# A change to a kernel

A Trainium2 kernel in Tile for eight cores. Each change is traced through the code before it is run; then its result is given, and at the end why.

## The inputs

From the reference program:

~~~python
kernel_name = 'mk_seq_postln_d1_jaxref_r4_2717a1'
~~~

The reference program's inputs, by name, type and shape, before any split over the cores:

~~~text
L0_attn_x: bfloat16 [16, 1024, 256]
L0_attn_Wq: bfloat16 [256, 256]
L0_attn_bq: bfloat16 [256]
L0_attn_Wk: bfloat16 [256, 256]
L0_attn_bk: bfloat16 [256]
L0_attn_Wv: bfloat16 [256, 256]
L0_attn_bv: bfloat16 [256]
L0_attn_Wo: bfloat16 [256, 256]
L0_attn_bo: bfloat16 [256]
L0_ffn_W1: bfloat16 [1024, 256]
L0_ffn_b1: bfloat16 [1024]
L0_ffn_W2: bfloat16 [256, 1024]
L0_ffn_b2: bfloat16 [256]
~~~

## The kernel

This version passes the check below.

~~~python
import math
import numpy as np
import ml_dtypes
import concourse.bass as bass
from concourse import mybir
BF = mybir.dt.bfloat16
F32 = mybir.dt.float32
AF = mybir.ActivationFunctionType
OP = mybir.AluOpType
AX = mybir.AxisListType
PSUM = bass.MemoryType.PSUM
B, S, D, H, HD, DFF = 2, 1024, 256, 16, 16, 1024
EPS_LN = 1e-5
EPS_Q = 1e-5
ALPHA = 1.3
VW = 32
def input_shard_spec():
    return {"L0_attn_x": (("core_a", "core_b", "hbm"), None, None)}
def _tables():
    inv = 1.0 / 10000.0 ** (np.arange(0, HD, 2, dtype=np.float32) / HD)
    fr = np.outer(np.arange(S, dtype=np.float32), inv.astype(np.float32))
    cos, sin = np.cos(fr), np.sin(fr)
    j = (np.arange(128) % HD) // 2
    sign = np.where(np.arange(128) % 2 == 0, -1.0, 1.0)
    ct = cos[:, j].T.astype(np.float32)
    st = (sin[:, j].T * sign[:, None]).astype(np.float32)
    tab = np.stack([ct.reshape(128, 2, 512), st.reshape(128, 2, 512)], axis=2)
    return np.ascontiguousarray(tab.reshape(128, 2048))
def _selectors():
    p = np.arange(128)
    r = p % 32
    sel = np.zeros((128, 8 + 256), np.float32)
    for par in range(2):
        own = (r // 16) == par
        slot = r == (16 if par == 0 else 0)
        sel[:, par * 4 + 0] = own
        sel[:, par * 4 + 1] = slot
        sel[:, par * 4 + 2] = ~slot
        for i in range(128):
            if own[i]:
                sel[i, 8 + par * 128 + (i // 32) * 32 + (16 if par == 0 else 0)] = -ALPHA / 256.0
    return sel
def kernel(tc, ins, outs):
    nc = tc.nc
    x_d = ins["L0_attn_x"]
    out_d = outs[0]
    bf = ml_dtypes.bfloat16
    idm_np = np.zeros((128, 256), np.float32)
    idm_np[:, 0:128] = np.eye(128)
    idm_np[np.arange(128) ^ 1, 128 + np.arange(128)] = 1.0
    idm_d = nc.inline_tensor(idm_np.astype(bf), name="c_idm")
    tab_d = nc.inline_tensor(_tables(), name="c_tab")
    sel_d = nc.inline_tensor(_selectors(), name="c_sel")
    import contextlib
    es = contextlib.ExitStack()
    with es:
        const = es.enter_context(tc.tile_pool(name="const", bufs=1))
        big = es.enter_context(tc.tile_pool(name="big", bufs=1))
        work = es.enter_context(tc.tile_pool(name="work", bufs=2))
        ptp = es.enter_context(tc.tile_pool(name="ptp", bufs=3))
        small = es.enter_context(tc.tile_pool(name="small", bufs=4))
        ps_s = es.enter_context(tc.tile_pool(name="ps_s", bufs=1, space=PSUM))
        ps_o = es.enter_context(tc.tile_pool(name="ps_o", bufs=1, space=PSUM))
        ps_m = es.enter_context(tc.tile_pool(name="ps_m", bufs=2, space=PSUM))
        idm = const.tile([128, 2, 128], BF, name="idm")
        nc.scalar.dma_start(out=idm[:], in_=idm_d[:, :].rearrange("p (r e) -> p r e", r=2))
        ident, swap = idm[:, 0, :], idm[:, 1, :]
        w_nat = {nm: work.tile([128, 2, D], BF, name=f"wn_{nm}", bufs=1) for nm in ("q", "k", "v", "o")}
        def load_w(eng, nm):
            eng.dma_start(out=w_nat[nm][:], in_=ins[f"L0_attn_W{nm}"][:, :].rearrange("(t p) d -> p t d", p=128))
        xs = [[big.tile([128, 4, D], BF, name=f"xs{b}{n}") for n in range(2)] for b in range(B)]
        def load_x(eng, b, n):
            eng.dma_start(out=xs[b][n][:], in_=x_d[b, n * 512:(n + 1) * 512, :].rearrange("(t p) d -> p t d", p=128))
        tab = [const.tile([128, 2, 512], F32, name=f"tab{n}") for n in range(2)]
        bcol = const.tile([128, 3, 2], BF, name="bcol")
        sel = const.tile([128, 8 + 256], F32, name="sel")
        load_w(nc.sync, "k")
        load_x(nc.sync, 0, 0)
        load_w(nc.scalar, "q")
        nc.scalar.dma_start(out=tab[0][:], in_=tab_d[:, 0:1024].rearrange("p (r s) -> p r s", r=2))
        for i, nm in ((0, "q"), (1, "k")):
            nc.gpsimd.dma_start(out=bcol[:, i, :], in_=ins[f"L0_attn_b{nm}"][:].rearrange("(m p) -> p m", p=128))
        load_x(nc.sync, 0, 1)
        nc.sync.dma_start(out=sel[:], in_=sel_d[:, :])
        nc.sync.dma_start(out=tab[1][:], in_=tab_d[:, 1024:2048].rearrange("p (r s) -> p r s", r=2))
        load_w(nc.sync, "v")
        load_w(nc.sync, "o")
        for n in range(2):
            load_x(nc.sync, 1, n)
        w1n = work.tile([128, 8, D], BF, name="w1n", bufs=1)
        nc.sync.dma_start(out=w1n[:], in_=ins["L0_ffn_W1"][:, :].rearrange("(t p) d -> p t d", p=128))
        w2n = work.tile([128, 2, DFF], BF, name="w2n", bufs=1)
        nc.sync.dma_start(out=w2n[:], in_=ins["L0_ffn_W2"][:, :].rearrange("(t p) f -> p t f", p=128))
        zeros = work.tile([128, 512], BF, name="rope0")
        nc.vector.memset(zeros[:], 0.0)
        warm = const.tile([128, 1], F32, name="warm")
        nc.vector.memset(warm[:], 0.0)
        nc.scalar.activation(out=warm[:], in_=warm[:], func=AF.Exp)
        ones_row = const.tile([1, 128], BF, name="ones_row")
        nc.gpsimd.memset(ones_row[:], 1.0)
        ones_sq = const.tile([128, 128], F32, name="ones_sq")
        nc.gpsimd.memset(ones_sq[:], 1.0)
        mhalf = const.tile([128, 2], F32, name="mhalf")
        nc.gpsimd.memset(mhalf[:], -0.5)
        V, kT, qT, xT = [], [], [], []
        for b in range(B):
            v_ = [big.tile([128, 2, H, VW], BF, name=f"V{b}{t}") for t in range(4)]
            for t in v_:
                nc.gpsimd.memset(t[:, :, :, HD + 1:VW], 0.0)
                nc.gpsimd.memset(t[:, :, :, HD:HD + 1], 1.0)
            V.append(v_)
            kT.append([[big.tile([128, 512], BF, name=f"kT{b}{g}{n}") for n in range(2)] for g in range(4)])
            qT.append([[big.tile([128, 512], BF, name=f"qT{b}{g}{n}") for n in range(2)] for g in range(4)])
            xT.append([big.tile([128, 2, 512], BF, name=f"xT{b}{n}") for n in range(2)])
        nc.gpsimd.dma_start(out=bcol[:, 2, :], in_=ins["L0_attn_bv"][:].rearrange("(m p) -> p m", p=128))
        b1c = const.tile([128, 8], BF, name="b1c")
        nc.gpsimd.dma_start(out=b1c[:], in_=ins["L0_ffn_b1"][:].rearrange("(m p) -> p m", p=128))
        rows = const.tile([1, 2, D], BF, name="rows")
        nc.gpsimd.dma_start(out=rows[:, 0, :], in_=ins["L0_attn_bo"][:].rearrange("(o d) -> o d", o=1))
        nc.gpsimd.dma_start(out=rows[:, 1, :], in_=ins["L0_ffn_b2"][:].rearrange("(o d) -> o d", o=1))
        def msb():
            return ps_m.tile([128, 512], F32, name="ms")
        def msbf(shape):
            return ps_m.tile(shape, BF, name="ms")
        def pro():
            turn[0] ^= 1
            return ps_s.tile([128, 3 - turn[0], 512], F32, name=f"sc{turn[0]}")
        def probf():
            turn[0] ^= 1
            return ps_s.tile([128, 3 - turn[0], 1024], BF, name=f"sc{turn[0]}")
        turn = [1]
        def heat(n):
            ps = ps_o.tile([128, 512], F32, name="acc")
            for _ in range(n):
                nc.tensor.matmul(ps[:], zeros[:, 0:128], zeros[:], start=True, stop=True)
        wT = {}
        for nm in ("q", "k"):
            wT[nm] = [const.tile([128, 2, 2, 128], BF, name=f"wT_{nm}{m}") for m in range(2)]
        def prep_qk(nm, m, early=False):
            w = w_nat[nm]
            t = wT[nm][m]
            ps = probf()[:, 0, 0:512] if early else msbf([128, 512])[:]
            for r in range(2):
                for c in range(2):
                    o = (r * 2 + c) * 128
                    nc.tensor.transpose(ps[:, o:o + 128], w[:, m, c * 128:(c + 1) * 128], idm[:, r, :])
            dst = t[:].rearrange("p r c e -> p (r c e)")
            if early:
                nc.scalar.copy(out=dst, in_=ps)
            else:
                nc.vector.tensor_copy(out=dst, in_=ps)
        def prep_plain(nm, eng=None):
            w = w_nat[nm]
            t = const.tile([128, 2, D], BF, name=f"wT_{nm}")
            ps = msbf([128, 2, D])
            for c in range(2):
                for et in range(2):
                    nc.tensor.transpose(ps[:, c, et * 128:(et + 1) * 128], w[:, et, c * 128:(c + 1) * 128], ident)
            if eng is nc.scalar:
                nc.scalar.copy(out=t[:], in_=ps[:])
            else:
                nc.vector.tensor_copy(out=t[:], in_=ps[:])
            wT[nm] = t
        def xt_piece(b, n, early=False):
            ps = probf()[:, 0:2, 0:512] if early else msbf([128, 2, 512])[:]
            for c in range(2):
                for t in range(4):
                    nc.tensor.transpose(ps[:, c, t * 128:(t + 1) * 128], xs[b][n][:, t, c * 128:(c + 1) * 128], ident)
            if early:
                nc.scalar.copy(out=xT[b][n][:, 0, :], in_=ps[:, 0, :])
                nc.vector.tensor_copy(out=xT[b][n][:, 1, :], in_=ps[:, 1, :])
            else:
                nc.vector.tensor_copy(out=xT[b][n][:], in_=ps)
        bias2 = const.tile([128, 2, 2, 2], F32, name="bias2")
        def prep_bias():
            ps = msb()
            for r in range(2):
                nc.tensor.matmul(ps[:, r * 4:r * 4 + 4], idm[:, r, :], bcol[:, 0:2, :].rearrange("p i m -> p (i m)"), start=True, stop=True)
            nc.vector.tensor_copy(out=bias2[:].rearrange("p i r m -> p r i m"), in_=ps[:, 0:8].rearrange("p (r i m) -> p r i m", r=2, i=2))
        bo_bc = const.tile([128, D], F32, name="bo_bc")
        b2_bc = const.tile([128, D], F32, name="b2_bc")
        def prep_rows():
            bvb = const.tile([128, 2, 128], BF, name="bvb")
            for c in range(2):
                nc.gpsimd.tensor_copy(out=bvb[:, c, :], in_=bcol[:, 2, c:c + 1].to_broadcast([128, 128]))
            yield 2
            ps = msb()
            for c in range(2):
                nc.tensor.matmul(ps[:, 0:D], bvb[:, c, :], wT["o"][:, c, :], start=(c == 0), stop=False)
            nc.tensor.matmul(ps[:, 0:D], ones_row[:], rows[:, 0, :], start=False, stop=True)
            nc.vector.tensor_copy(out=bo_bc[:], in_=ps[:, 0:D])
            yield 1
            ps = msb()
            nc.tensor.matmul(ps[:, 0:D], ones_row[:], rows[:, 1, :], start=True, stop=True)
            nc.vector.tensor_copy(out=b2_bc[:], in_=ps[:, 0:D])
            yield 1
        comp = {}
        def proj(b, nm, m, n, early=False):
            i = 0 if nm == "q" else 1
            cp = work.tile([128, 512], BF, name=f"cp_{nm}{m}{n}", bufs=1)
            comp[(b, nm, m, n)] = cp
            ab = []
            big_ps = pro() if early is True else None
            for r in range(2):
                ps = big_ps[:, r, :] if early is True else msb()[:]
                for c in range(2):
                    nc.tensor.matmul(ps, wT[nm][m][:, r, c, :], xT[b][n][:, c, :], start=(c == 0), stop=(c == 1))
                t = work.tile([128, 512], F32, name=f"rope{r}")
                nc.vector.scalar_tensor_tensor(out=t[:], in0=ps, scalar=bias2[:, i, r, m:m + 1], in1=tab[n][:, r, :], op0=OP.add, op1=OP.mult)
                ab.append(t)
                if r == 0:
                    yield 1
            eng = nc.vector if early else nc.gpsimd
            eng.tensor_tensor(out=cp[:], in0=ab[0][:], in1=ab[1][:], op=OP.add)
            yield 1
        def k_split(b, m, par, n):
            nc.vector.tensor_scalar(out=kT[b][m * 2 + par][n][:], in0=comp[(b, "k", m, n)][:], scalar1=sel[:, par * 4:par * 4 + 1], scalar2=sel[:, par * 4 + 1:par * 4 + 2], op0=OP.mult, op1=OP.add)
        wsel = {}
        def wsel_piece(b, m):
            ks = small.tile([128, 1], F32, name="ks")
            nc.vector.tensor_reduce(out=ks[:], in_=comp[(b, "k", m, 0)][:, 0:256], axis=AX.X, op=OP.add, apply_absolute_value=True)
            w = work.tile([128, 2, 128], BF, name=f"wsel{m}", bufs=1)
            nc.vector.tensor_scalar(out=w[:].rearrange("p a e -> p (a e)"), in0=sel[:, 8:264], scalar1=ks[:], scalar2=None, op0=OP.mult)
            wsel[(b, m)] = w
        absq = {}
        def abs_piece(b, m, n):
            aq = work.tile([128, 512], BF, name=f"aq{m}{n}", bufs=1)
            cq = comp[(b, "q", m, n)]
            nc.vector.scalar_tensor_tensor(out=aq[:], in0=cq[:], scalar=-1.0, in1=cq[:], op0=OP.mult, op1=OP.max)
            absq[(b, m, n)] = aq
        def q_split(b, m, par, n, early=False):
            ps = pro()[:, 0, :] if early else msb()[:]
            nc.tensor.matmul(ps, wsel[(b, m)][:, par, :], absq[(b, m, n)][:], start=True, stop=True)
            nc.vector.scalar_tensor_tensor(out=qT[b][m * 2 + par][n][:], in0=comp[(b, "q", m, n)][:], scalar=sel[:, par * 4 + 2:par * 4 + 3], in1=ps, op0=OP.mult, op1=OP.add)
        def v_piece(b, t2):
            ps = msb()
            for u in range(2):
                t = t2 * 2 + u
                for c in range(2):
                    nc.tensor.matmul(ps[:, u * D:(u + 1) * D], xT[b][t // 4][:, c, (t % 4) * 128:(t % 4 + 1) * 128], wT["v"][:, c, :], start=(c == 0), stop=(c == 1))
            nc.vector.tensor_copy(out=V[b][t2][:, :, :, 0:HD], in_=ps[:].rearrange("p (u h d) -> p u h d", u=2, d=HD))
        w1T = const.tile([128, 2, DFF], BF, name="w1T")
        w2T = const.tile([128, 8, D], BF, name="w2T")
        qw = {}
        def quant(src, n, nm):
            s = small.tile([128, 2], F32, name="gs")
            flat = src[:].rearrange("p a b -> p (a b)")
            for hf in range(2):
                nc.vector.tensor_reduce(out=s[:, hf:hf + 1], in_=flat[:, hf * 1024:(hf + 1) * 1024], axis=AX.X, op=OP.add, apply_absolute_value=True)
                yield 1
            ps = msb()
            nc.tensor.matmul(ps[:, 0:2], ones_sq[:], s[:], start=True, stop=True)
            th = const.tile([128, 4], F32, name=f"th_{nm}")
            nc.vector.tensor_reduce(out=th[:, 2:3], in_=ps[:, 0:2], axis=AX.X, op=OP.add)
            nc.vector.tensor_scalar(out=th[:, 0:1], in0=th[:, 2:3], scalar1=0.5 / n, scalar2=0.5 * EPS_Q, op0=OP.mult, op1=OP.add)
            nc.vector.tensor_scalar(out=th[:, 1:2], in0=th[:, 0:1], scalar1=-1.0, scalar2=None, op0=OP.mult)
            yield 1
            neg = work.tile([128, 2048], BF, name="qneg", bufs=1)
            q = work.tile(list(src.shape), BF, name=f"qw_{nm}", bufs=1)
            qf = q[:].rearrange("p a b -> p (a b)")
            nc.vector.tensor_scalar(out=neg[:], in0=flat, scalar1=th[:, 1:2], scalar2=None, op0=OP.is_lt)
            yield 1
            nc.vector.tensor_scalar(out=qf, in0=flat, scalar1=th[:, 0:1], scalar2=None, op0=OP.is_gt)
            yield 1
            nc.gpsimd.tensor_tensor(out=qf, in0=qf, in1=neg[:], op=OP.subtract)
            yield 1
            qw[nm] = q
        def late_prep():
            prep_plain("o")
            yield 1
            yield from prep_rows()
            yield from quant(w1n, 1024.0 * 256.0, "w1")
            yield from quant(w2n, 1024.0 * 256.0, "w2")
            for c in range(2):
                ps = msbf([128, DFF])
                for t in range(8):
                    nc.tensor.transpose(ps[:, t * 128:(t + 1) * 128], qw["w1"][:, t, c * 128:(c + 1) * 128], ident)
                nc.vector.tensor_copy(out=w1T[:, c, :], in_=ps[:])
                yield 1
            for hf in range(2):
                ps = msbf([128, 4, D])
                for f in range(4):
                    for dt_ in range(2):
                        ft = hf * 4 + f
                        nc.tensor.transpose(ps[:, f, dt_ * 128:(dt_ + 1) * 128], qw["w2"][:, dt_, ft * 128:(ft + 1) * 128], ident)
                nc.vector.tensor_copy(out=w2T[:, hf * 4:(hf + 1) * 4, :], in_=ps[:])
                yield 1
        chunks = [(0, 0, 512), (0, 512, 512), (1, 0, 512), (1, 512, 256), (1, 768, 128), (1, 896, 128)]
        steps, ends = [], []
        flow = []
        for ci, (b, q0, nq) in enumerate(chunks):
            flow += [(ci, g, kc, j) for g in range(4) for kc in range(8 * nq // 512) for j in range(4)]
            ends.append(len(flow))
        while sum(map(len, steps)) < len(flow):
            at = sum(map(len, steps))
            steps.append(flow[at:at + (2 if len(steps) % 2 else 3)])
        nsteps = len(steps)
        ends = [next(i for i in range(nsteps) if sum(map(len, steps[:i + 1])) >= e) for e in ends]
        rden = const.tile([128, len(chunks) * 4, 16], F32, name="rden")
        o_t, pts, acc = {}, {}, {}
        def scores(i):
            us = steps[i]
            ps = ps_s.tile([128, 3 - i % 2, 512], F32, name=f"sc{i % 2}")
            for kk in range(4):
                for a, (ci, g, kc, j) in enumerate(us):
                    b, q0, nq = chunks[ci]
                    kpu = 512 // nq
                    if kk >= kpu:
                        continue
                    kt = kc * kpu + kk
                    r = slice(32 * j, 32 * j + 32)
                    nc.tensor.matmul(
                        ps[:, a, kk * nq:(kk + 1) * nq], kT[b][g][kt // 4][r, (kt % 4) * 128:(kt % 4 + 1) * 128],
                        qT[b][g][q0 // 512][r, q0 % 512:q0 % 512 + nq], start=True, stop=True)
            pt = ptp.tile([128, 3 - i % 2, 512], BF, name=f"pt{i % 2}")
            nc.scalar.activation(out=pt[:, 0:len(us), :], in_=ps[:, 0:len(us), :], func=AF.Exp, scale=0.25)
            for a, u in enumerate(us):
                pts[u] = pt[:, a, :]
        def pv(u):
            ci, g, kc, j = u
            b, q0, nq = chunks[ci]
            kpu, nqt = 512 // nq, nq // 128
            pt = pts.pop(u)
            if kc == 0 and j == 0:
                acc[(ci, g)] = (ps_o.tile([128, nqt, 4, VW], F32, name="acc"), [])
            a, st = acc[(ci, g)]
            h = (g // 2) * 8 + 2 * j + g % 2
            for kk in range(kpu):
                kt = kc * kpu + kk
                for qt in range(nqt):
                    is_st = kt == 0 and j == 0 and qt == 0
                    col = kk * nq + qt * 128
                    ins_ = nc.tensor.matmul(
                        a[:, qt, j, :], pt[:, col:col + 128], V[b][kt // 2][:, kt % 2, h, :],
                        start=is_st, stop=(kt == 7 and j == 3 and qt == nqt - 1), skip_group_check=True)
                    if is_st:
                        st.append(ins_)
                    elif kt == 0:
                        tc.add_manual_dep(ins_.ins, st[0].ins.name, mybir.DependencyInfo(mybir.DependencyClass.NoSync, mybir.DependencyReason.DATA), reason="bank start")
            if kt == 7 and j == 3:
                if g == 0:
                    o_t[ci] = work.tile([128, nqt, D], BF, name="o_t")
                r = rden[:, ci * 4 + g, 0:4 * nqt].rearrange("p (a c) -> p a c", c=4)
                nc.vector.reciprocal(out=r, in_=a[:, :, :, HD])
                ov = o_t[ci][:].rearrange("p q (m j e d) -> p q m j e d", m=2, j=4, e=2)[:, :, g // 2, :, g % 2, :]
                nc.vector.tensor_tensor(out=ov, in0=a[:, :, :, 0:HD], in1=r.unsqueeze(3).to_broadcast([128, nqt, 4, HD]), op=OP.mult)
        def rstd_of(mv, n):
            r = small.tile([128, 2], F32, name="rstd")
            nc.gpsimd.tensor_scalar(out=r[:, 0:n], in0=mv[:, 0:n, 1], scalar1=EPS_LN, scalar2=None, op0=OP.add)
            nc.gpsimd.tensor_tensor(out=r[:, 0:n], in0=r[:, 0:n], in1=mhalf[:, 0:n], op=OP.pow)
            return r
        def tail(ci, last=False):
            b, q0, nq = chunks[ci]
            nqt = nq // 128
            pairs = [list(range(a, min(a + 2, nqt))) for a in range(0, nqt, 2)]
            o = o_t[ci]
            x_ = xs[b][q0 // 512]
            xb = work.tile([128, nqt, D], F32, name="xb", bufs=1)
            for qt in range(nqt):
                nc.gpsimd.tensor_tensor(out=xb[:, qt, :], in0=x_[:, q0 % 512 // 128 + qt, :], in1=bo_bc[:], op=OP.add)
            def transposed(src, nm):
                ps = msbf([128, 2, nq])
                for qt in range(nqt):
                    for c in range(2):
                        nc.tensor.transpose(ps[:, c, qt * 128:(qt + 1) * 128], src[:, qt, c * 128:(c + 1) * 128], ident)
                t = work.tile([128, 2, nq], BF, name=nm)
                nc.vector.tensor_copy(out=t[:], in_=ps[:])
                return t
            def norm(qts, t, mv, r, dst):
                for u, qt in enumerate(qts):
                    nc.vector.tensor_scalar(out=dst[:, qt, :], in0=t[:, u, :], scalar1=mv[:, u, 0:1], scalar2=r[:, u:u + 1], op0=OP.subtract, op1=OP.mult)
            def stats(ps, res, qts):
                n = len(qts)
                t = work.tile([128, 2, D], F32, name="t1")
                nc.vector.tensor_tensor(out=t[:, 0:n, :], in0=ps[:, 0:n * D].rearrange("p (u d) -> p u d", u=n), in1=res[:, qts[0]:qts[0] + n, :], op=OP.add)
                mv = small.tile([128, 2, 2], F32, name="mv")
                for u in range(n):
                    bs = small.tile([128, 6], F32, name="bs")
                    nc.vector.bn_stats(out=bs[:], in_=t[:, u, :])
                    nc.vector.bn_aggr(out=mv[:, u, :], in_=bs[:])
                return t, mv, rstd_of(mv, n)
            oT = transposed(o, "oT")
            yield 2
            x1 = work.tile([128, nqt, D], BF, name="x1")
            xr = work.tile([128, nqt, D], F32, name="xb", bufs=1)
            pend = []
            for qts in pairs:
                ps = msb()
                for u, qt in enumerate(qts):
                    for c in range(2):
                        nc.tensor.matmul(ps[:, u * D:(u + 1) * D], oT[:, c, qt * 128:(qt + 1) * 128], wT["o"][:, c, :], start=(c == 0), stop=(c == 1))
                pend.append((qts,) + stats(ps, xb, qts))
                yield 1 + (qts is pairs[-1])
            for qts, t, mv, r in pend:
                norm(qts, t, mv, r, x1)
                for qt in qts:
                    nc.gpsimd.tensor_tensor(out=xr[:, qt, :], in0=x1[:, qt, :], in1=b2_bc[:], op=OP.add)
                yield 1 + (qts is pairs[-1])
            x1T = transposed(x1, "x1T")
            yield 2
            hT = work.tile([128, 8, nq], BF, name="hT", bufs=1)
            fpb = 512 // nq
            for f0 in range(0, 8, fpb):
                ps = msb()
                for f in range(f0, f0 + fpb):
                    o_ = (f - f0) * nq
                    for c in range(2):
                        nc.tensor.matmul(ps[:, o_:o_ + nq], w1T[:, c, f * 128:(f + 1) * 128], x1T[:, c, :], start=(c == 0), stop=(c == 1))
                for f in range(f0, f0 + fpb):
                    o_ = (f - f0) * nq
                    if last and f0 >= 4:
                        nc.scalar.activation(out=hT[:, f, :], in_=ps[:, o_:o_ + nq], func=AF.Relu, bias=b1c[:, f:f + 1])
                    else:
                        nc.vector.tensor_scalar(out=hT[:, f, :], in0=ps[:, o_:o_ + nq], scalar1=b1c[:, f:f + 1], scalar2=0.0, op0=OP.add, op1=OP.max)
                yield 1 + f0 // (8 - fpb)
            ob = work.tile([128, nqt, D], BF, name="ob")
            pend = []
            for qts in pairs:
                ps = msb()
                n = 0
                for u, qt in enumerate(qts):
                    for f in range(8):
                        nc.tensor.matmul(ps[:, u * D:(u + 1) * D], hT[:, f, qt * 128:(qt + 1) * 128], w2T[:, f, :], start=(f == 0), stop=(f == 7))
                        n += 1
                        if n % 4 == 0 and n < 8 * len(qts):
                            yield 1
                pend.append((qts,) + stats(ps, xr, qts))
                yield 1 + (qts is pairs[-1])
            for qts, t, mv, r in pend:
                norm(qts, t, mv, r, ob)
            send(ci, ob)
            yield 1
        def send(ci, ob):
            b, q0, nq = chunks[ci]
            nqt = nq // 128
            ev = work.tile([128, 8, nqt, D], BF, name="ev", bufs=1)
            with tc.collective(replica_groups=[list(range(8))], shared_outs=[ev[:]], sems=1) as cc:
                (recv,) = cc.sems
                cc.remote_dma_broadcast_einops(ev[:].rearrange("p r t d -> p r (t d)"), ob[:].rearrange("p t d -> p (t d)"), remote_sem=recv, repeat="R p f -> S p R f")
                cc.wait_inc(recv, 16, acquire=[ev[:]])
            dst = out_d[:, :, :].rearrange("(r b) s d -> b r s d", b=2)[b][:, q0:q0 + nq, :].rearrange("r (t p) d -> p r t d", p=128)
            last = ci == len(chunks) - 1
            if nqt == 1:
                for hf in range(2):
                    (nc.scalar if last and hf else nc.sync).dma_start(out=dst[:, hf * 4:(hf + 1) * 4, 0, :], in_=ev[:, hf * 4:(hf + 1) * 4, 0, :])
            else:
                for r in range(8):
                    nc.sync.dma_start(out=dst[:, r], in_=ev[:, r, :, :])
        def drain(gen):
            for _ in gen:
                pass
        es.enter_context(tc.manual_schedule(engines={mybir.EngineType.PE, mybir.EngineType.Activation, mybir.EngineType.DVE}))
        heat(10)
        prep_qk("k", 0, early=True)
        prep_qk("q", 0, early=True)
        heat(3)
        xt_piece(0, 0, early=True)
        prep_bias()
        drain(proj(0, "k", 0, 0, early=True))
        drain(proj(0, "q", 0, 0, early=True))
        k_split(0, 0, 0, 0)
        wsel_piece(0, 0)
        abs_piece(0, 0, 0)
        q_split(0, 0, 0, 0, early=True)
        def rest0():
            b = 0
            prep_plain("v", nc.vector)
            xt_piece(b, 1)
            yield 0
            v_piece(b, 0)
            yield 1
            yield from proj(b, "k", 0, 1, early=2)
            v_piece(b, 1)
            yield 1
            k_split(b, 0, 0, 1)
            v_piece(b, 2)
            yield 1
            q_split(b, 0, 1, 0)
            k_split(b, 0, 1, 0)
            k_split(b, 0, 1, 1)
            yield 1
            v_piece(b, 3)
            yield 1
            prep_qk("k", 1)
            yield 1
            prep_qk("q", 1)
            yield 1
            yield from proj(b, "k", 1, 0)
            yield from proj(b, "q", 1, 0)
            wsel_piece(b, 1)
            yield from proj(b, "k", 1, 1)
            abs_piece(b, 1, 0)
            k_split(b, 1, 0, 0)
            k_split(b, 1, 1, 0)
            yield 2
            q_split(b, 1, 0, 0)
            yield 1
            q_split(b, 1, 1, 0)
            k_split(b, 1, 0, 1)
            k_split(b, 1, 1, 1)
            yield 1
            yield from proj(b, "q", 0, 1)
            yield from proj(b, "q", 1, 1)
            abs_piece(b, 0, 1)
            yield 1
            q_split(b, 0, 0, 1)
            abs_piece(b, 1, 1)
            yield 1
            q_split(b, 0, 1, 1)
            yield 1
            q_split(b, 1, 0, 1)
            yield 1
            q_split(b, 1, 1, 1)
            yield 1
        def batch(b):
            for n in range(2):
                xt_piece(b, n)
                yield 2
            for m in range(2):
                yield from proj(b, "k", m, 0)
                yield from proj(b, "k", m, 1)
                wsel_piece(b, m)
                yield from proj(b, "q", m, 0)
                k_split(b, m, 0, 0)
                k_split(b, m, 1, 0)
                yield from proj(b, "q", m, 1)
                k_split(b, m, 0, 1)
                k_split(b, m, 1, 1)
                abs_piece(b, m, 0)
                if m == 0:
                    for t2 in range(2):
                        v_piece(b, t2)
                        yield 1
                abs_piece(b, m, 1)
                if m == 0:
                    for t2 in range(2):
                        v_piece(b, t2 + 2)
                        yield 1
                else:
                    yield 2
                for n in range(2):
                    for par in range(2):
                        q_split(b, m, par, n)
                        yield 1
        todo = [(0, rest0), (0, late_prep), (0, lambda: batch(1))]
        todo += [(ends[c] + 3, lambda c=c: tail(c)) for c in range(len(chunks) - 1)]
        active = []
        def fill(i):
            while len(active) < 2 and todo and todo[0][0] <= i:
                active.append([todo.pop(0)[1](), 0])
            for ent in list(active):
                if ent[1] > i:
                    continue
                try:
                    ent[1] = i + next(ent[0])
                    if ent[1] == i:
                        ent[1] = i + next(ent[0])
                    return
                except StopIteration:
                    active.remove(ent)
        held = []
        scores(0)
        for i in range(nsteps):
            if i + 1 < nsteps:
                scores(i + 1)
            if i > 0:
                us = held + steps[i - 1]
                held = []
                for n, u in enumerate(us):
                    if u[2] == 0 and u[3] == 0 and n > 0:
                        held = us[n:]
                        break
                    pv(u)
            fill(i)
        for u in held + steps[-1]:
            pv(u)
        i = nsteps
        while todo or active:
            fill(i)
            i += 1
        drain(tail(len(chunks) - 1, last=True))
~~~

## The check

Each version is built for the chip and then run in the instruction-level simulator with its race detector on. The run must end, and the outputs must be finite and agree with the reference within bounds. A version can fail by a data race, a semaphore race, a deadlock, NaN or inf, wrong values, a read of memory that it has not written, or a refusal by the build. The simulator fills memory that was never written with NaN and refuses most reads of bytes that still belong to an earlier tile. Tile gives a tile its slot at its first write; tiles of one tag take their slots in the order in which the code first writes them, while other ready work may be reordered; a deadlock over slots is found when the kernel is built.

## Change 1, to the kernel above

~~~diff
--- before.py
+++ after.py
@@ -14,6 +14,7 @@
 EPS_Q = 1e-5
 ALPHA = 1.3
 VW = 32
+RATE = 0.82
 def input_shard_spec():
     return {"L0_attn_x": (("core_a", "core_b", "hbm"), None, None)}
 def _tables():
@@ -87,10 +88,11 @@
         load_w(nc.sync, "o")
         for n in range(2):
             load_x(nc.sync, 1, n)
-        w1n = work.tile([128, 8, D], BF, name="w1n", bufs=1)
-        nc.sync.dma_start(out=w1n[:], in_=ins["L0_ffn_W1"][:, :].rearrange("(t p) d -> p t d", p=128))
-        w2n = work.tile([128, 2, DFF], BF, name="w2n", bufs=1)
-        nc.sync.dma_start(out=w2n[:], in_=ins["L0_ffn_W2"][:, :].rearrange("(t p) f -> p t f", p=128))
+        ffw = work.tile([128, 5, 2048], BF, name="ev", bufs=1)
+        w1n = ffw[:, 0, :].rearrange("p (t d) -> p t d", d=D)
+        w2n = ffw[:, 1, :].rearrange("p (t d) -> p t d", d=DFF)
+        nc.sync.dma_start(out=w1n, in_=ins["L0_ffn_W1"][:, :].rearrange("(t p) d -> p t d", p=128))
+        nc.sync.dma_start(out=w2n, in_=ins["L0_ffn_W2"][:, :].rearrange("(t p) f -> p t f", p=128))
         zeros = work.tile([128, 512], BF, name="rope0")
         nc.vector.memset(zeros[:], 0.0)
         warm = const.tile([128, 1], F32, name="warm")
@@ -244,7 +246,7 @@
         qw = {}
         def quant(src, n, nm):
             s = small.tile([128, 2], F32, name="gs")
-            flat = src[:].rearrange("p a b -> p (a b)")
+            flat = ffw[:, src, :]
             for hf in range(2):
                 nc.vector.tensor_reduce(out=s[:, hf:hf + 1], in_=flat[:, hf * 1024:(hf + 1) * 1024], axis=AX.X, op=OP.add, apply_absolute_value=True)
                 yield 1
@@ -255,22 +257,21 @@
             nc.vector.tensor_scalar(out=th[:, 0:1], in0=th[:, 2:3], scalar1=0.5 / n, scalar2=0.5 * EPS_Q, op0=OP.mult, op1=OP.add)
             nc.vector.tensor_scalar(out=th[:, 1:2], in0=th[:, 0:1], scalar1=-1.0, scalar2=None, op0=OP.mult)
             yield 1
-            neg = work.tile([128, 2048], BF, name="qneg", bufs=1)
-            q = work.tile(list(src.shape), BF, name=f"qw_{nm}", bufs=1)
-            qf = q[:].rearrange("p a b -> p (a b)")
-            nc.vector.tensor_scalar(out=neg[:], in0=flat, scalar1=th[:, 1:2], scalar2=None, op0=OP.is_lt)
+            neg = ffw[:, 2, :]
+            qf = ffw[:, 3 + src, :]
+            nc.vector.tensor_scalar(out=neg, in0=flat, scalar1=th[:, 1:2], scalar2=None, op0=OP.is_lt)
             yield 1
             nc.vector.tensor_scalar(out=qf, in0=flat, scalar1=th[:, 0:1], scalar2=None, op0=OP.is_gt)
             yield 1
-            nc.gpsimd.tensor_tensor(out=qf, in0=qf, in1=neg[:], op=OP.subtract)
-            yield 1
-            qw[nm] = q
+            nc.gpsimd.tensor_tensor(out=qf, in0=qf, in1=neg, op=OP.subtract)
+            yield 1
+            qw[nm] = qf.rearrange("p (t d) -> p t d", d=D if src == 0 else DFF)
         def late_prep():
             prep_plain("o")
             yield 1
             yield from prep_rows()
-            yield from quant(w1n, 1024.0 * 256.0, "w1")
-            yield from quant(w2n, 1024.0 * 256.0, "w2")
+            yield from quant(0, 1024.0 * 256.0, "w1")
+            yield from quant(1, 1024.0 * 256.0, "w2")
             for c in range(2):
                 ps = msbf([128, DFF])
                 for t in range(8):
@@ -285,7 +286,7 @@
                         nc.tensor.transpose(ps[:, f, dt_ * 128:(dt_ + 1) * 128], qw["w2"][:, dt_, ft * 128:(ft + 1) * 128], ident)
                 nc.vector.tensor_copy(out=w2T[:, hf * 4:(hf + 1) * 4, :], in_=ps[:])
                 yield 1
-        chunks = [(0, 0, 512), (0, 512, 512), (1, 0, 512), (1, 512, 256), (1, 768, 128), (1, 896, 128)]
+        chunks = [(0, 0, 512), (0, 512, 512), (1, 0, 256), (1, 256, 256), (1, 512, 256), (1, 768, 128), (1, 896, 128)]
         steps, ends = [], []
         flow = []
         for ci, (b, q0, nq) in enumerate(chunks):
@@ -433,7 +434,7 @@
         def send(ci, ob):
             b, q0, nq = chunks[ci]
             nqt = nq // 128
-            ev = work.tile([128, 8, nqt, D], BF, name="ev", bufs=1)
+            ev = work.tile([128, 8, nqt, D], BF, name="ev" if nq > 128 else "evs", bufs=1 if nq > 128 else 2)
             with tc.collective(replica_groups=[list(range(8))], shared_outs=[ev[:]], sems=1) as cc:
                 (recv,) = cc.sems
                 cc.remote_dma_broadcast_einops(ev[:].rearrange("p r t d -> p r (t d)"), ob[:].rearrange("p t d -> p (t d)"), remote_sem=recv, repeat="R p f -> S p R f")
@@ -545,9 +546,14 @@
         todo = [(0, rest0), (0, late_prep), (0, lambda: batch(1))]
         todo += [(ends[c] + 3, lambda c=c: tail(c)) for c in range(len(chunks) - 1)]
         active = []
+        credit = [0.0]
+        count = {}
         def fill(i):
             while len(active) < 2 and todo and todo[0][0] <= i:
                 active.append([todo.pop(0)[1](), 0])
+            credit[0] = min(credit[0] + (1.0 if i < 24 or i >= nsteps - 14 else RATE), 2.0)
+            if credit[0] < 1.0:
+                return
             for ent in list(active):
                 if ent[1] > i:
                     continue
@@ -555,27 +561,31 @@
                     ent[1] = i + next(ent[0])
                     if ent[1] == i:
                         ent[1] = i + next(ent[0])
+                    credit[0] -= 1.0
+                    count[id(ent[0])] = count.get(id(ent[0]), 0) + 1
                     return
                 except StopIteration:
+                    print("DONE", i, count[id(ent[0])], len(todo))
                     active.remove(ent)
-        held = []
+        queue, done = [], []
         scores(0)
         for i in range(nsteps):
             if i + 1 < nsteps:
                 scores(i + 1)
             if i > 0:
-                us = held + steps[i - 1]
-                held = []
-                for n, u in enumerate(us):
-                    if u[2] == 0 and u[3] == 0 and n > 0:
-                        held = us[n:]
+                queue += [(i - 1, u) for u in steps[i - 1]]
+                while queue:
+                    at, u = queue[0]
+                    if u[2] == 0 and u[3] == 0 and i < at + 3 and any(v[1] != u[1] or v[0] != u[0] for _, v in done[-1:]):
                         break
+                    queue.pop(0)
+                    done.append((at, u))
                     pv(u)
             fill(i)
-        for u in held + steps[-1]:
+        for u in [u for _, u in queue] + steps[-1]:
             pv(u)
+        todo.append((0, lambda: tail(len(chunks) - 1, last=True)))
         i = nsteps
         while todo or active:
             fill(i)
             i += 1
-        drain(tail(len(chunks) - 1, last=True))
~~~

### Trace

1. The hunks in order.
 - `RATE = 0.82`: a new constant, read in `fill`.
 - `ffw` [128,5,2048] BF under tag "ev" replaces `w1n`, `w2n`, and (in `quant`) `qneg`, `qw_w1`, `qw_w2`.
 - `quant(src, ...)` takes index 0 or 1. `flat = ffw[:, src, :]`, neg is row 2, q is row 3+src.
 - `chunks`: (1,0,512) becomes (1,0,256) and (1,256,256), seven chunks in all.
 - `send`: tag "ev" for nq > 128, "evs" with two slots otherwise.
 - `fill`: a credit gate, a count and a print.
 - The `held` list becomes `queue`/`done`, which may hold a group start until `at + 3`.
 - The last tail moves into `todo`.

2. Space. Five tiles of 4096 B leave (20480 B). Tag "ev" grows from 16384 to 20480 B, "evs" adds 8192 B, and `rden` grows by 256 B. The total shrinks.

3. `ffw` contents. Are all rows written before they are read? Rows 0 and 1 come from the two sync DMAs, row 2 from the `is_lt` write, and rows 3 and 4 from `is_gt` and then the gpsimd subtract. Row 2 is reused by w2 after w1's subtract has read it, an ordering that Tile tracks. The views match: 8*256 = 2*1024 = 2048. The slot's next tile is chunk 0's `ev`, first written in `send`, after the transposes of `late_prep`. That closes.

4. The split chunks. For (1,256,256), `q0 % 512` = 256, so `qT` columns 256:512 are read. `x_` index is 2+qt, kc runs 0..3 and kpu = 2. In the tail fpb = 2, so f0 = 0,2,4,6. In bounds.

5. The pv queue. A unit of step s is popped by iteration s+3 at the latest: only a group start blocks, and only while `i < at + 3`. `scores(i+1)` reuses the pt slot of step i-5, popped by i-2. Three slots per parity suffice. A tail starts at `ends[c] + 3`, and its `fill` comes after the pops of that iteration, so `o_t` is complete. For the first group `done[-1:]` is empty, so it pops at once.

6. The pace of `fill` changes how the generators interleave on PE and DVE, whose program order `tc.manual_schedule` fixes. Does any interleaving need a slot whose release comes later on the same queue? Turn counts:
 - rest0: 27.
 - late_prep: 1 + 3 + 6 + 6 + 4 = 20.
 - batch: 2 + 16 + 13 = 31.
 - A 512 tail: oT 1, pairs 2, norms 2, x1T 1, FFN 8, final 8, norm and send 1 = 23.

 There are 512 units at 2.5 per step, so nsteps = 205. ends[0] = 50 and ends[1] = 102, so tail 0 may start at 53 and tail 1 at 105.

7. By hand through i = 54. Up to i = 23 every call spends one credit: rest0 turns 1–16 at 0–15, late_prep turn 1 at 16, rest0 17–23 at 17–23. Credit is 0. At 24 it is .82, no turn. rest0 turns 24–27 fall at 25–28. At 30 rest0 stops and late_prep takes turn 2 (credit .74). Batch turn 1 is at 31. late_prep turns 3–20 run from 32 to 53, with skips at 35, 40, 46, 51. At 54 late_prep stops and batch takes turn 2 (.42), due at 56.

8. Tail 0 against batch. At 55 tail 0 enters and takes turn 1 (.24). Batch turns 3–16 run from 56 to 72, skipping 57, 62, 68. At 73 the credit is 1.00 up to rounding. Whether the turn falls at 73 or 74, the credit after 74 is .82, so both cases meet. Batch turn 27 is at 86 and yields 2; tail 0 turn 2 is at 87; batch turns 28–31 are at 88, 89, 91, 92. Batch stops at 93 and tail 0 takes turn 3, yielding 2. Batch is ready before `scores(102)` at i = 101. The slow rate does not starve chunk 2's inputs.

9. Tail 0 alone. Turns 4, 5, 6, 7 fall at 95, 96, 98, 100, with the credit capped at 2.0. Turns 8–11 are at 101–104 (.28). At 105 tail 1 enters, but tail 0 stands first and takes turn 12 (.10). 106 is a skip (.92). Turn 13 is at 107 (.74) and turn 14 at 108 (.56). Turn 14 is f0 = 7, so `yield 1 + f0 // (8 - fpb)` gives 2: due at 110.

10. At 109 the credit is 1.38, tail 0 is not due, and tail 1 takes its first turn: `xb` adds and oT transposes. Does `xb` (one slot) block? It waits for tail 0's `xr`, read by the final stats adds on DVE. Those adds need no later gpsimd result, since `rstd` feeds only `norm`. No cycle there.

11. Final stage of tail 0: turns 15, 16 at 110, 111 (.02), skip 112, turns 17–20 at 113–116 (.12), skip 117, turn 21 at 118 (.76), turn 22 at 119 (.58). Turn 18 issued `stats` for the first pair and turn 22 for the second. Each writes `t = work.tile([128, 2, D], F32, name="t1")`, and `work` has bufs=2. Both "t1" slots are therefore held for the `pend` list. Turn 22 ends with `yield 1 + (qts is pairs[-1])` = 2, so tail 0 is due at 121.

12. At 120 the credit is 1.40 and tail 1 has been due since 111. It takes its second turn: the projection of its first pair and `stats(ps, xb, qts)`, whose DVE `tensor_tensor` is the first write of a third "t1" tile. That needs the slot of tail 0's first pair, released only after `norm(qts, t, mv, r, ob)` reads it. That `norm` is issued on DVE in turn 23, at i = 121, behind the waiting write. The DVE stream waits on its own later instruction, which is a cycle.

13. Was this spacing safe at one turn per step? Without the gate, batch ends at 79, tail 0's turn 22 falls at 104, and tail 1 takes its first turn at 105, the `xb` adds and oT transposes. Turn 23 follows at 106, before any `stats` of tail 1. The gate delays tail 0 by 15 steps while tail 1 may still start at 105, so tail 1 gets two turns inside it instead of one.

14. Margin. The fault needs tail 1 to be active at the gap after turn 14 and credit in both gaps. It enters three steps before turn 14, and the credits there are 1.38 and 1.40. A miscount of one turn would hardly remove it.

15. Weighing. Storage sharing, chunk indices and the pv queue close. The certain fault is the slot cycle on "t1" between tails 0 and 1 on the fixed DVE order, to be met when the kernel is built, before any value is computed. The forecast is a deadlock.

Verdict before the run: it deadlocks (chance of passing: 8 in 100).

### Result

The version deadlocked.

~~~text
concourse.bass_interp.DeadlockException: Deadlock detected!
Tile t1_2884 (needed by I-2885, InstTensorTensor from kernel.py::376) is waiting for a slot of tag 't1' (without tag= or offset=, a tile's tag is its name) of pool 'work' (bufs=2); all of that tag's slots are held by t1_2725, t1_2850.
Tile acc_2981 (needed by I-2982, InstMatmult from kernel.py::334) is waiting for a slot of tag 'acc' (without tag= or offset=, a tile's tag is its name) of pool 'ps_o' (bufs=1); all of that tag's slots are held by acc_2792.
If the tiles on a line above must be live at the same time, raise bufs= for their tag or give some of them another tag.
Core 0, ins I-2888, InstBNStats from kernel.py::380 deadlocked waiting for instruction I-2885, InstTensorTensor from kernel.py::376 to complete in instruction I-2888
Core 0, ins I-2889, InstBNStatsAggregate from kernel.py::381 deadlocked waiting for instruction I-2888, InstBNStats from kernel.py::380 to complete in instruction I-2889
Core 0, ins I-2891, InstBNStats from kernel.py::380 deadlocked waiting for instruction I-2885, InstTensorTensor from kernel.py::376 to complete in instruction I-2891
Core 0, ins I-2891, InstBNStats from kernel.py::380 deadlocked waiting for instruction I-2889, InstBNStatsAggregate from kernel.py::381 to start in instruction I-2891
Core 0, ins I-2891, InstBNStats from kernel.py::380 deadlocked waiting for instruction I-2888, InstBNStats from kernel.py::380 to start in instruction I-2891
Core 0, ins I-2892, InstBNStatsAggregate from kernel.py::381 deadlocked waiting for instruction I-2891, InstBNStats from kernel.py::380 to complete in instruction I-2892
Core 0, ins I-2894, InstTensorScalarPtr from kernel.py::350 deadlocked waiting for instruction I-2889, InstBNStatsAggregate from kernel.py::381 to complete in instruction I-2894
Core 0, ins I-2894, InstTensorScalarPtr from kernel.py::350 deadlocked waiting for instruction I-2892, InstBNStatsAggregate from kernel.py::381 to complete in instruction I-2894
[cut]
~~~

## Trying a fix

Step 12 found it. I-2885, whose `t1_2884` waits, is its third "t1" writer; holders `t1_2725` and `t1_2850` match the pairs of turns 18 and 22. The `acc_2981` wait likely follows from the stopped DVE. The repair supplies slots for two active tails of two pairs each.

~~~diff
--- before.py
+++ after.py
@@ -373,5 +373,5 @@
             def stats(ps, res, qts):
                 n = len(qts)
-                t = work.tile([128, 2, D], F32, name="t1")
+                t = work.tile([128, 2, D], F32, name="t1", bufs=4)
                 nc.vector.tensor_tensor(out=t[:, 0:n, :], in0=ps[:, 0:n * D].rearrange("p (u d) -> p u d", u=n), in1=res[:, qts[0]:qts[0] + n, :], op=OP.add)
                 mv = small.tile([128, 2, 2], F32, name="mv")
~~~

`active` holds two generators and a tail keeps at most two "t1" tiles, so four slots cover every spacing. They add 4096 B per partition, below the 7936 B that the change frees. Tags `mv` and `rstd` already have four slots. Counting on, each later tail's second turn comes after the previous tail's final `stats`, at 149, 165, 184, 199 and 210, so the single `xb` slot closes. A fault in values or races, not reached so far, is the remaining risk. Chance of passing: 84 in 100.

The patched version passed the check.

The passing run confirms that four "t1" slots close the cycle and that nothing hidden behind it fails the check; the patched version was not run on a chip. The patch cures the fault and adds no order. It gives up 4096 B per partition and no part of the change. Matching the holders to turns 18 and 22 stays a recount, not printed. The single `xb` slot still rests on the turn spacing, so it is another place to mend if the pace changes again.

## Why change 1 failed

A tile keeps its slot until its last use. When that use is issued on an engine behind the write that waits for the slot, no other slot of the tag can come free, and the order there is fixed by `tc.manual_schedule`, neither can run. The rule comes from the code and the message.

The same `t1` line stood safely in the passing kernel. One turn per step there left tail 1 its `xb` adds and transposes, no `stats`, in the gap before tail 0's `norm`; the lines were protected by that spacing, not by their slot count.

On a chip. The build stops while the instructions are being ordered, so no program exists and nothing reaches a chip.

The trace in hindsight. Steps 11 and 12 decided it and hold, and so does the ungated order of step 13. The rounding doubt of step 8 does not matter, since both cases meet. Step 14's "would hardly remove it" was a judgement, not run; the results settle that the cycle exists and that more slots on "t1" alone remove it in the patched version.

To carry over. When a change alters the pace at which generators interleave on engines with a fixed order, count for each shared tag how many tiles one generator holds across a yield, and check whether another can write that tag before the release is issued.
